# A change to a kernel

A Trainium2 kernel in Tile for eight cores. Each change is traced through the code before it is run; then its result is given, and at the end why.

## The inputs

From the reference program:

~~~python
kernel_name = 'mk_xattn_ffn_d1_seqx_r4_cd7249'
~~~

The reference program's inputs, by name, type and shape, before any split over the cores:

~~~text
x: bfloat16 [64, 128, 256]
ctx_1024: bfloat16 [64, 128, 256]
L0_xattn_Wq: bfloat16 [256, 256]
L0_xattn_bq: bfloat16 [256]
L0_xattn_Wk: bfloat16 [256, 256]
L0_xattn_bk: bfloat16 [256]
L0_xattn_Wv: bfloat16 [256, 256]
L0_xattn_bv: bfloat16 [256]
L0_xattn_Wo: bfloat16 [256, 256]
L0_xattn_bo: bfloat16 [256]
L0_ffn_kernel_router_DE: bfloat16 [256, 8]
L0_ffn_kernel_gating_EDF: bfloat16 [8, 256, 512]
L0_ffn_kernel_up_EDF: bfloat16 [8, 256, 512]
L0_ffn_kernel_down_EFD: bfloat16 [8, 512, 256]
~~~

## The kernel

This version passes the check below.

~~~python
import concourse.tile as tile
import concourse.bass as bass
from concourse import mybir
from concourse.ap import dram_disjoint_views
from concourse.libnrt import PhysicalAddress, logical_to_physical_core_id, get_dma_mask_from_physical
from concourse.masks import make_identity
BF = mybir.dt.bfloat16
F32 = mybir.dt.float32
I32 = mybir.dt.int32
U32 = mybir.dt.uint32
AF = mybir.ActivationFunctionType
ALU = mybir.AluOpType
AX = mybir.AxisListType
ET = mybir.EngineType
NH = 2
T = 4
TOK = T * 128
NE = 8
NB = (2 * TOK + NE * 127) // 128
XW = 129
BIG = 1 << 20
def input_shard_spec():
    s = (("core_a", "core_b", "hbm"), None, None)
    return {"x": s, "ctx_1024": s}
def kernel(tc, ins, outs):
    nc = tc.nc
    out = outs[0]
    ov = out.rearrange("(r b) s d -> s r b d", r=8)
    groups = [list(range(8))]
    with (
        tc.sbuf_pool(name="cst", bufs=1) as cst,
        tc.tile_pool(name="dr", bufs=1, space=bass.MemoryType.DRAM) as dr,
        tc.sbuf_pool(name="wk", bufs=2) as wk,
        tc.psum_pool(name="pss", bufs=3) as pss,
        tc.psum_pool(name="psm", bufs=3) as psm,
        tc.psum_pool(name="psg", bufs=1) as psg,
    ):
        rcv = [cst.tile([128, 8, T, 256], BF, name=f"rcv{h}") for h in range(NH)]
        res = [cst.tile([128, T, 256], BF, name=f"res{h}") for h in range(NH)]
        with tc.collective(replica_groups=groups, shared_outs=[r[:] for r in rcv], sems=NH) as cc:
            build(tc, nc, ins, ov, cst, dr, wk, pss, psm, psg, rcv, res, cc)
def build(tc, nc, ins, ov, cst, dr, wk, pss, psm, psg, rcv, res, cc):
    V, S, G, P, SP = nc.vector, nc.scalar, nc.gpsimd, nc.tensor, nc.sync
    pid = SP.partition_id()
    x_sb, c_sb = [], []
    for h in range(NH):
        xt = cst.tile([128, T, 256], BF, name=f"x{h}")
        ct = cst.tile([128, T, 256], BF, name=f"c{h}")
        x_sb.append(xt)
        c_sb.append(ct)
    def load_xc(h):
        SP.dma_start(out=x_sb[h][:], in_=ins["x"][h * T:(h + 1) * T].rearrange("b s d -> s b d"))
        S.dma_start(out=c_sb[h][:], in_=ins["ctx_1024"][h * T:(h + 1) * T].rearrange("b s d -> s b d"))
    load_xc(0)
    Wq = cst.tile([128, 2, 256], BF, name="Wq")
    Wk = cst.tile([128, 2, 256], BF, name="Wk")
    Wv = cst.tile([128, 2, 256], BF, name="Wv")
    WoX = cst.tile([128, 2, 264], BF, name="WoX")
    IWr = cst.tile([128, 2, 264], BF, name="IWr")
    for t_, n_ in ((Wq, "L0_xattn_Wq"), (Wk, "L0_xattn_Wk"), (Wv, "L0_xattn_Wv")):
        SP.dma_start(out=t_[:], in_=ins[n_].rearrange("(k p) n -> p k n", p=128))
    brow = cst.tile([8, 128], BF, name="brow")
    for i, n_ in enumerate(("bq", "bk", "bo")):
        S.dma_start(out=brow[2 * i:2 * i + 2, :], in_=ins["L0_xattn_" + n_].rearrange("(m p) -> m p", p=128))
    bvb = cst.tile([128, 256], BF, name="bvb")
    S.dma_start(out=bvb[:], in_=ins["L0_xattn_bv"][:].partition_broadcast(128))
    SP.dma_start(out=WoX[:, :, 0:256], in_=ins["L0_xattn_Wo"].rearrange("(k p) n -> p k n", p=128))
    Wr = cst.tile([128, 2, 8], BF, name="Wr")
    S.dma_start(out=Wr[:], in_=ins["L0_ffn_kernel_router_DE"].rearrange("(k p) n -> p k n", p=128))
    cpad = cst.tile([128, 264], BF, name="cpad")
    V.memset(cpad[:], 0.0)
    S.dma_start(out=cpad[0:1, 0:256], in_=ins["L0_xattn_bo"].rearrange("(o n) -> o n", o=1))
    for h in range(1, NH):
        load_xc(h)
    Wg = cst.tile([128, NE * 1024], BF, name="Wg")
    Wu = cst.tile([128, NE * 1024], BF, name="Wu")
    Wd = cst.tile([128, NE * 1024], BF, name="Wd")
    for e in range(NE):
        for w, n_, k in ((Wg, "kernel_gating_EDF", 2), (Wu, "kernel_up_EDF", 2), (Wd, "kernel_down_EFD", 4)):
            SP.dma_start(
                out=w[:, e * 1024:(e + 1) * 1024].rearrange("p (k n) -> p k n", k=k),
                in_=ins["L0_ffn_" + n_][e].rearrange("(k p) n -> p k n", p=128),
            )
    ident = cst.tile([128, 128], BF, name="ident")
    make_identity(nc, ident[:])
    ones = cst.tile([128, 128], BF, name="ones")
    V.memset(ones[:], 1.0)
    tri = cst.tile([128, 128], BF, name="tri")
    G.affine_select(out=tri[:], in_=ones[:], pattern=[[1, 128]], compare_op=ALU.is_gt, fill=0.0, base=0, channel_multiplier=-1)
    onesel = cst.tile([128, 128], BF, name="onesel")
    V.memset(onesel[:], 0.0)
    V.memset(onesel[0:1, :], 1.0)
    V.memset(onesel[32:33, :], 1.0)
    def iota_f(name, shape, pattern, base, cm):
        ti = cst.tile(shape, I32, name=name + "_i")
        G.iota(ti[:], pattern=pattern, base=base, channel_multiplier=cm)
        tf = cst.tile(shape, F32, name=name)
        V.tensor_copy(tf[:], ti[:])
        return tf
    mhalf = cst.tile([128, 1], F32, name="mhalf")
    G.memset(mhalf[:], -0.5)
    pi = cst.tile([128, 1], I32, name="pi")
    G.iota(pi[:], pattern=[[0, 1]], base=0, channel_multiplier=1)
    par = cst.tile([128, 1], I32, name="par")
    V.tensor_scalar(out=par[:], in0=pi[:], scalar1=4, scalar2=1, op0=ALU.logical_shift_right, op1=ALU.bitwise_and)
    modd = cst.tile([128, 1], F32, name="modd")
    V.tensor_copy(modd[:], par[:])
    meven = cst.tile([128, 1], F32, name="meven")
    V.tensor_scalar(out=meven[:], in0=modd[:], scalar1=-1.0, scalar2=1.0, op0=ALU.mult, op1=ALU.add)
    iota8 = iota_f("iota8", [128, 1, 8], [[0, 1], [1, 8]], 0, 0)
    ebase = iota_f("ebase", [128, 1, 8], [[0, 1], [TOK, 8]], 0, 0)
    jrow = iota_f("jrow", [128, NB], [[1, NB]], 0, 0)
    b128 = iota_f("b128", [128, 1, T], [[0, 1], [128, T]], 0, 0)
    pcol = iota_f("pcol", [128, 1], [[0, 1]], 0, 1)
    bps = psm.tile([128, 8], BF, name="mm")
    P.transpose(bps[:, 0:6], brow[0:6, :], ident[0:6, 0:6])
    bcol = cst.tile([128, 6], F32, name="bcol")
    V.tensor_copy(bcol[:], bps[:, 0:6])
    V.memset(IWr[:], 0.0)
    for k in range(2):
        V.tensor_copy(IWr[:, k, k * 128:(k + 1) * 128], ident[:])
        V.tensor_copy(IWr[:, k, 256:264], Wr[:, k, :])
    bob = cst.tile([128, 2, 128], BF, name="bob")
    for k in range(2):
        V.tensor_scalar(out=bob[:, k, :], in0=ones[:], scalar1=bcol[:, 4 + k:5 + k], scalar2=None, op0=ALU.mult)
    sp_ = psm.tile([128, 16], F32, name="mm")
    for k in range(2):
        P.matmul(sp_[:, 0:8], lhsT=ones[:], rhs=Wr[:, k, :], start=(k == 0), stop=(k == 1))
    for k in range(2):
        P.matmul(sp_[:, 8:16], lhsT=bob[:, k, :], rhs=Wr[:, k, :], start=(k == 0), stop=(k == 1))
    csum = cst.tile([128, 1, 8], F32, name="csum")
    V.tensor_copy(csum[:, 0, :], sp_[:, 0:8])
    br = cst.tile([128, 8], F32, name="br")
    V.tensor_copy(br[:], sp_[:, 8:16])
    V.tensor_copy(cpad[0:1, 256:264], br[0:1, :])
    brh = cst.tile([128, 8], BF, name="brh")
    V.tensor_copy(brh[:], br[:])
    V.tensor_tensor(out=cpad[32:33, 256:264], in0=br[32:33, :], in1=brh[32:33, :], op=ALU.subtract)
    wot = psm.tile([128, 2, 256], BF, name="mm")
    for kd in range(2):
        for m in range(2):
            P.transpose(wot[:, kd, m * 128:(m + 1) * 128], WoX[:, m, kd * 128:(kd + 1) * 128], ident[:])
    WoT = cst.tile([128, 2, 256], BF, name="WoT")
    V.tensor_copy(WoT[:], wot[:])
    mps = psm.tile([128, 2, 8], F32, name="mm")
    for m in range(2):
        for kd in range(2):
            P.matmul(mps[:, m, :], lhsT=WoT[:, kd, m * 128:(m + 1) * 128], rhs=Wr[:, kd, :], start=(kd == 0), stop=(kd == 1))
    MLO = cst.tile([128, 2, 8], BF, name="MLO")
    V.tensor_copy(WoX[:, :, 256:264], mps[:])
    V.tensor_tensor(out=MLO[:], in0=mps[:], in1=WoX[:, :, 256:264], op=ALU.subtract)
    NROW = NE * TOK + NB * 128
    xg_d = [nc.dram_tensor(f"xgd{h}", [NROW, XW], I32, kind="Internal") for h in range(NH)]
    y_d = [nc.dram_tensor(f"yd{h}", [2 * TOK, 256], BF, kind="Internal") for h in range(NH)]
    def scatter(key, **kw):
        i = G.indirect_dma_start(**kw)
        tc.declare_no_dep(i.ins, group=key, reason="the index lists of these scatters are disjoint")
        tc.add_to_no_dep_group(key, i.ins)
        return i
    zt = cst.tile([128, XW * 8], I32, name="zt")
    G.memset(zt[:], 0)
    xr, Vaug = [], []
    for h in range(NH):
        xg2 = xg_d[h][:].rearrange("(q p a) c -> q p (a c)", p=128, a=1)
        nfull = NROW // 1024
        for q in range(0, nfull):
            SP.dma_start(
                out=xg_d[h][q * 1024:(q + 1) * 1024, :].rearrange("(p a) c -> p (a c)", a=8), in_=zt[:]
            )
        rem_ = NROW - nfull * 1024
        if rem_:
            a = rem_ // 128
            SP.dma_start(
                out=xg_d[h][nfull * 1024:, :].rearrange("(p a) c -> p (a c)", a=a), in_=zt[:, 0:a * XW]
            )
        t_ = cst.tile([128, T, 2, XW], I32, name=f"xr{h}")
        G.iota(t_[:, :, :, 128], pattern=[[256, T], [1, 2]], base=0, channel_multiplier=2)
        xr.append(t_)
        va = cst.tile([128, T, 16, 17], BF, name=f"va{h}")
        G.memset(va[:], 1.0)
        Vaug.append(va)
    x2L = [cst.tile([128, T, 264], F32, name=f"x2L{h}") for h in range(NH)]
    mv2 = [cst.tile([128, T, 2], F32, name=f"mvb{h}") for h in range(NH)]
    rs2 = [cst.tile([128, T], F32, name=f"rsb{h}") for h in range(NH)]
    wts = [cst.tile([128, T, 2], F32, name=f"wts{h}") for h in range(NH)]
    recs = [cst.tile([128, T, 16], F32, name=f"recs{h}") for h in range(NH)]
    def attention(h):
        st = wk.tile([128, T, 6], F32, name="st")
        mv = wk.tile([128, T, 2], F32, name="mv")
        rs = wk.tile([128, T], F32, name="rs")
        nm = wk.tile([128, T], F32, name="nm")
        for t in range(T):
            V.bn_stats(out=st[:, t, :], in_=x_sb[h][:, t, :])
            V.bn_aggr(out=mv[:, t, :], in_=st[:, t, :])
        G.tensor_scalar(out=rs[:], in0=mv[:, :, 1], scalar1=1e-5, scalar2=None, op0=ALU.add)
        G.tensor_tensor(out=rs[:], in0=rs[:], in1=mhalf[:, 0:1].to_broadcast([128, T]), op=ALU.pow)
        V.scalar_tensor_tensor(out=nm[:], in0=mv[:, :, 0], scalar=-1.0, in1=rs[:], op0=ALU.mult, op1=ALU.mult)
        xn = wk.tile([128, T, 256], BF, name="xn")
        for t in range(T):
            V.tensor_scalar(out=xn[:, t, :], in0=x_sb[h][:, t, :], scalar1=rs[:, t:t + 1], scalar2=nm[:, t:t + 1], op0=ALU.mult, op1=ALU.add)
        def tp(src, name, eng):
            ps = psm.tile([128, 2, TOK], BF, name="mm")
            for t in range(T):
                for k in range(2):
                    P.transpose(ps[:, k, t * 128:(t + 1) * 128], src[:, t, k * 128:(k + 1) * 128], ident[:])
            o = wk.tile([128, 2, TOK], BF, name=name)
            if eng is S:
                S.copy(o[:], ps[:])
            else:
                V.tensor_copy(o[:], ps[:])
            return o
        cT = tp(c_sb[h], "cT", S)
        xnT = tp(xn, "xnT", V)
        KT = wk.tile([128, 2, TOK], BF, name="KT")
        for m in range(2):
            ps = psm.tile([128, TOK], F32, name="mm")
            for k in range(2):
                P.matmul(ps[:], lhsT=Wk[:, k, m * 128:(m + 1) * 128], rhs=cT[:, k, :], start=(k == 0), stop=(k == 1))
            S.activation(KT[:, m, :], ps[:], AF.Identity, bias=bcol[:, 2 + m:3 + m])
        Qm = wk.tile([128, 2, T, 2, 128], BF, name="Qm")
        for m in range(2):
            ps = psm.tile([128, TOK], F32, name="mm")
            for k in range(2):
                P.matmul(ps[:], lhsT=Wq[:, k, m * 128:(m + 1) * 128], rhs=xnT[:, k, :], start=(k == 0), stop=(k == 1))
            qt = wk.tile([128, T, 128], BF, name="qt")
            S.activation(qt[:].rearrange("p t q -> p (t q)"), ps[:], AF.Identity, bias=bcol[:, m:m + 1])
            V.tensor_scalar(out=Qm[:, m, :, 0, :], in0=qt[:], scalar1=meven[:], scalar2=None, op0=ALU.mult)
            V.tensor_scalar(out=Qm[:, m, :, 1, :], in0=qt[:], scalar1=modd[:], scalar2=None, op0=ALU.mult)
        va = Vaug[h]
        for t in range(0, T, 2):
            ps = psm.tile([128, 2, 256], F32, name="mm")
            for u in range(2):
                for k in range(2):
                    P.matmul(ps[:, u, :], lhsT=cT[:, k, (t + u) * 128:(t + u + 1) * 128], rhs=Wv[:, k, :], start=(k == 0), stop=(k == 1))
            for u in range(2):
                V.tensor_tensor(out=va[:, t + u, :, 0:16], in0=ps[:, u, :].rearrange("p (a b) -> p a b", b=16), in1=bvb[:].rearrange("p (a b) -> p a b", b=16), op=ALU.add)
        xT = tp(x_sb[h], "xT", S)
        for t in range(T):
            E_ = wk.tile([128, 4, 2, 2, 128], BF, name="E_")
            sg = [pss.tile([128, 2, 2, 128], F32, name="sc") for g in range(4)] if False else None
            tiles = []
            for g in range(4):
                s_ps = pss.tile([128, 2, 2, 128], F32, name="sc")
                for m in range(2):
                    P.matmul(
                        s_ps[:, m, :, :], lhsT=KT[32 * g:32 * g + 32, m, t * 128:(t + 1) * 128],
                        rhs=Qm[32 * g:32 * g + 32, m, t, :, :], start=True, stop=True, tile_position=(32 * g, 0),
                    )
                S.activation(E_[:, g], s_ps[:], AF.Exp, scale=0.25)
            o_ps = psm.tile([128, 16, 17], F32, name="mm")
            for hd in range(16):
                m, g, pr = hd // 8, (hd % 8) // 2, hd % 2
                P.matmul(o_ps[:, hd, :], lhsT=E_[:, g, m, pr, :], rhs=va[:, t, hd, :], start=True, stop=True)
            rec = recs[h][:, t, :]
            V.reciprocal(rec, o_ps[:, :, 16])
            ob = wk.tile([128, 16, 16], BF, name="ob")
            V.tensor_tensor(out=ob[:], in0=o_ps[:, :, 0:16], in1=rec.unsqueeze(2).to_broadcast([128, 16, 16]), op=ALU.mult)
            ops = psm.tile([128, 2, 128], BF, name="mm")
            for k in range(2):
                P.transpose(ops[:, k, :], ob[:, 8 * k:8 * k + 8, :].rearrange("p a b -> p (a b)"), ident[:])
            oT = wk.tile([128, 2, 128], BF, name="oT")
            V.tensor_copy(oT[:], ops[:])
            x2p = psm.tile([128, 264], F32, name="mm")
            for k in range(2):
                P.matmul(x2p[:], lhsT=xT[:, k, t * 128:(t + 1) * 128], rhs=IWr[:, k, :], start=(k == 0), stop=False)
            P.matmul(x2p[:], lhsT=onesel[:], rhs=cpad[:], start=False, stop=False)
            for k in range(2):
                P.matmul(x2p[:], lhsT=oT[:, k, :], rhs=WoX[:, k, :], start=False, stop=False)
            for k in range(2):
                P.matmul(x2p[:, 256:264], lhsT=oT[:, k, :], rhs=MLO[:, k, :], start=False, stop=(k == 1))
            S.copy(x2L[h][:, t, :], x2p[:])
            st2 = wk.tile([128, 6], F32, name="st2")
            V.bn_stats(out=st2[:], in_=x2L[h][:, t, 0:256])
            V.bn_aggr(out=mv2[h][:, t, :], in_=st2[:])
            nm2 = wk.tile([128, 1], F32, name="nm2")
            G.tensor_scalar(out=rs2[h][:, t:t + 1], in0=mv2[h][:, t, 1:2], scalar1=1e-5, scalar2=None, op0=ALU.add)
            G.tensor_tensor(out=rs2[h][:, t:t + 1], in0=rs2[h][:, t:t + 1], in1=mhalf[:], op=ALU.pow)
            V.scalar_tensor_tensor(out=nm2[:], in0=mv2[h][:, t, 0:1], scalar=-1.0, in1=rs2[h][:, t:t + 1], op0=ALU.mult, op1=ALU.mult)
            xrb = xr[h][:].bitcast(BF)
            V.tensor_scalar(out=xrb[:, t, 0, 0:256], in0=x2L[h][:, t, 0:256], scalar1=rs2[h][:, t:t + 1], scalar2=nm2[:], op0=ALU.mult, op1=ALU.add)
            G.tensor_copy(xr[h][:, t, 1, 0:128], xr[h][:, t, 0, 0:128])
    def b3(ap, n):
        return ap.unsqueeze(2).to_broadcast([128, T, n])
    blk = []
    def router(h):
        f = lambda n, sh=(128, T, 8), d=F32: wk.tile(list(sh), d, name=n)
        L, A = f("L"), f("A")
        V.tensor_tensor(out=A[:], in0=csum[:].to_broadcast([128, T, 8]), in1=b3(mv2[h][:, :, 0], 8), op=ALU.mult)
        V.tensor_tensor(out=L[:], in0=x2L[h][:, :, 256:264], in1=A[:], op=ALU.subtract)
        V.tensor_tensor(out=L[:], in0=L[:], in1=b3(rs2[h][:], 8), op=ALU.mult)
        top, ix = f("top"), f("ix", d=U32)
        for t in range(T):
            V.max(out=top[:, t, :], in_=L[:, t, :])
            V.max_index(out=ix[:, t, :], in_max=top[:, t, :], in_values=L[:, t, :])
        ixf = f("ixf", (128, T, 2))
        V.tensor_copy(ixf[:], ix[:, :, 0:2])
        oh = [f("oh0"), f("oh1")]
        for k in range(2):
            V.tensor_tensor(out=oh[k][:], in0=iota8[:].to_broadcast([128, T, 8]), in1=b3(ixf[:, :, k], 8), op=ALU.is_equal)
        M = f("M", d=BF)
        V.tensor_tensor(out=M[:], in0=oh[0][:], in1=oh[1][:], op=ALU.add)
        rp = psm.tile([128, 2, T, 8], F32, name="mm")
        P.matmul(rp[:, 0, :, :], lhsT=tri[:], rhs=M[:], start=True, stop=False)
        for j in range(1, T):
            P.matmul(rp[:, 0, j:T, :], lhsT=ones[:], rhs=M[:, 0:T - j, :], start=False, stop=(j == T - 1))
        for t in range(T):
            P.matmul(rp[:, 1, 0, :], lhsT=ones[:], rhs=M[:, t, :], start=(t == 0), stop=(t == T - 1), skip_group_check=True)
        R = f("R")
        V.tensor_tensor(out=R[:], in0=rp[:, 0, :, :], in1=ebase[:].to_broadcast([128, T, 8]), op=ALU.add)
        n = f("n", (128, 8))
        V.tensor_copy(n[:], rp[:, 1, 0, :])
        idx = cst.tile([128, 2, T], I32, name=f"idx{h}")
        for k in range(2):
            V.tensor_tensor(out=A[:], in0=R[:], in1=oh[k][:], op=ALU.mult)
            idf = f("idf", (128, T))
            V.tensor_reduce(out=idf[:], in_=A[:], axis=AX.X, op=ALU.add)
            V.tensor_copy(idx[:, k, :], idf[:])
        for t in range(T):
            for k in range(2):
                scatter(
                    f"sx{h}", out=xg_d[h][:], out_offset=bass.IndirectOffsetOnAxis(ap=idx[:, k, t:t + 1], axis=0),
                    in_=xr[h][:, t, k, :], in_offset=None, bounds_check=NE * TOK - 1, oob_is_err=False,
                )
        nb4 = f("nb4", (128, 8, T))
        V.tensor_tensor(out=nb4[:], in0=n[:].unsqueeze(2).to_broadcast([128, 8, T]), in1=b128[:].to_broadcast([128, 8, T]), op=ALU.is_gt)
        nb = f("nb", (128, 8))
        V.tensor_reduce(out=nb[:], in_=nb4[:], axis=AX.X, op=ALU.add)
        C = f("C", (128, 1, 8))
        V.tensor_tensor_scan(out=C[:, 0, :], data0=nb[:], data1=nb[:], initial=0.0, op0=ALU.add, op1=ALU.bypass)
        le = f("le", (128, NB, 8))
        bj = lambda ap: ap.unsqueeze(2).to_broadcast([128, NB, 8])
        V.tensor_tensor(out=le[:], in0=C[:].to_broadcast([128, NB, 8]), in1=bj(jrow[:]), op=ALU.is_le)
        ej = f("ej", (128, NB))
        V.tensor_reduce(out=ej[:], in_=le[:], axis=AX.X, op=ALU.add)
        le2 = f("le2", (128, NB, 8))
        V.tensor_tensor(out=le2[:], in0=le[:], in1=nb[:].unsqueeze(1).to_broadcast([128, NB, 8]), op=ALU.mult)
        cx = f("cx", (128, NB))
        V.tensor_reduce(out=cx[:], in_=le2[:], axis=AX.X, op=ALU.add)
        bjv = f("bjv", (128, NB))
        V.tensor_tensor(out=bjv[:], in0=jrow[:], in1=cx[:], op=ALU.subtract)
        V.tensor_scalar(out=bjv[:], in0=bjv[:], scalar1=128.0, scalar2=None, op0=ALU.mult)
        tab = cst.tile([128, 2, NB], I32, name=f"tab{h}")
        rowf = f("rowf", (128, NB))
        V.scalar_tensor_tensor(out=rowf[:], in0=ej[:], scalar=float(TOK), in1=bjv[:], op0=ALU.mult, op1=ALU.add)
        V.tensor_copy(tab[:, 0, :], rowf[:])
        ef = f("ef", (128, NB))
        V.tensor_scalar(out=ef[:], in0=ej[:], scalar1=7.0, scalar2=1024.0, op0=ALU.min, op1=ALU.mult)
        V.tensor_copy(tab[:, 1, :], ef[:])
        V.tensor_tensor(out=le[:], in0=iota8[:].to_broadcast([128, NB, 8]), in1=bj(ej[:]), op=ALU.is_equal)
        V.tensor_tensor(out=le[:], in0=le[:], in1=n[:].unsqueeze(1).to_broadcast([128, NB, 8]), op=ALU.mult)
        nj = f("nj", (128, NB))
        V.tensor_reduce(out=nj[:], in_=le[:], axis=AX.X, op=ALU.add)
        V.tensor_tensor(out=nj[:], in0=nj[:], in1=bjv[:], op=ALU.subtract)
        val = cst.tile([128, NB], I32, name=f"val{h}")
        V.tensor_scalar(out=val[:], in0=nj[:], scalar1=pcol[:], scalar2=None, op0=ALU.is_gt)
        des = cst.tile([128, NB], I32, name=f"des{h}")
        G.memset(des[:], BIG)
        blk.append((tab, val, des))
        ex = f("ex")
        V.tensor_tensor(out=ex[:], in0=top[:], in1=b3(top[:, :, 0], 8), op=ALU.subtract)
        S.activation(ex[:], ex[:], AF.Exp)
        sm = f("sm", (128, T))
        V.tensor_reduce(out=sm[:], in_=ex[:], axis=AX.X, op=ALU.add)
        V.reciprocal(sm[:], sm[:])
        d = f("d", (128, T))
        V.tensor_tensor(out=d[:], in0=ex[:, :, 1], in1=ex[:, :, 0], op=ALU.subtract)
        V.tensor_tensor(out=d[:], in0=d[:], in1=sm[:], op=ALU.mult)
        S.activation(d[:], d[:], AF.Exp)
        V.tensor_scalar(out=d[:], in0=d[:], scalar1=1.0, scalar2=None, op0=ALU.add)
        V.reciprocal(wts[h][:, :, 0], d[:])
        V.tensor_scalar(out=wts[h][:, :, 1], in0=wts[h][:, :, 0], scalar1=-1.0, scalar2=1.0, op0=ALU.mult, op1=ALU.add)
    def moe(h):
        tab, val, des = blk[h]
        for j in range(NB):
            rr = nc.values_load(tab[0:1, 0, j:j + 1], engines=(ET.SP,), min_val=0, max_val=NROW - 128, skip_runtime_bounds_check_because="row comes from block counts bounded by the token count")
            er = nc.values_load(tab[0:1, 1, j:j + 1], engines=(ET.PE,), min_val=0, max_val=7 * 1024, skip_runtime_bounds_check_because="clamped to the last expert")
            xg = wk.tile([128, XW], I32, name="xg", bufs=3)
            SP.dma_start(out=xg[:], in_=xg_d[h][bass.ds(rr, 128), :])
            V.copy_predicated(des[:, j:j + 1], val[:, j:j + 1], xg[:, 128:129])
            xb = xg[:].bitcast(BF)
            tp_ = psm.tile([128, 2, 128], BF, name="mm")
            for k in range(2):
                P.transpose(tp_[:, k, :], xb[:, k * 128:(k + 1) * 128], ident[:])
            xgT = wk.tile([128, 2, 128], BF, name="xgT")
            V.tensor_copy(xgT[:], tp_[:])
            gp = psg.tile([128, 4, 128], F32, name="gp")
            up = psg.tile([128, 4, 128], F32, name="up")
            for ps, w in ((gp, Wg), (up, Wu)):
                for m in range(4):
                    for k in range(2):
                        P.matmul(ps[:, m, :], lhsT=w[:, bass.ds(er + (k * 512 + m * 128), 128)], rhs=xgT[:, k, :], start=(k == 0), stop=(k == 1))
            sl = wk.tile([128, 4, 128], BF, name="sl")
            S.activation(sl[:], gp[:], AF.Silu)
            hT = wk.tile([128, 4, 128], BF, name="hT")
            V.tensor_tensor(out=hT[:], in0=up[:], in1=sl[:], op=ALU.mult)
            yp = psm.tile([128, 256], F32, name="mm")
            for k in range(4):
                P.matmul(yp[:], lhsT=hT[:, k, :], rhs=Wd[:, bass.ds(er + k * 256, 256)], start=(k == 0), stop=(k == 3))
            ys = wk.tile([128, 256], BF, name="ys", bufs=3)
            S.copy(ys[:], yp[:])
            scatter(
                f"sy{h}", out=y_d[h][:], out_offset=bass.IndirectOffsetOnAxis(ap=des[:, j:j + 1], axis=0),
                in_=ys[:], in_offset=None, bounds_check=2 * TOK - 1, oob_is_err=False,
            )
    def finish(h):
        yv = y_d[h][:].rearrange("(t p k) d -> p t (k d)", p=128, k=2)
        yc = wk.tile([128, T, 2, 256], BF, name="yc")
        SP.dma_start(out=yc[:].rearrange("p t k d -> p t (k d)"), in_=yv)
        for t in range(T):
            tmp = wk.tile([128, 256], F32, name="tmp")
            V.scalar_tensor_tensor(out=tmp[:], in0=yc[:, t, 0, :], scalar=wts[h][:, t, 0:1], in1=x2L[h][:, t, 0:256], op0=ALU.mult, op1=ALU.add)
            V.scalar_tensor_tensor(out=res[h][:, t, :], in0=yc[:, t, 1, :], scalar=wts[h][:, t, 1:2], in1=tmp[:], op0=ALU.mult, op1=ALU.add)
        for arm in tc.SwitchCoreId([ET.Pool]):
            me = arm.logical % 8
            here = int(arm) % 128
            if me == 0:
                cc.wait_entry_barrier(synchronizes=[rcv[h][:]])
                tot = 0
                for r in range(1, 8):
                    ph = logical_to_physical_core_id(arm.logical + r, arm.node_id_4)
                    tot += bin(get_dma_mask_from_physical(ph, here)).count("1")
                cc.wait_inc(cc.sems[h], tot, acquire=[rcv[h][:]])
            else:
                dst = logical_to_physical_core_id(arm.logical - me, arm.node_id_4)
                pa = PhysicalAddress.from_phys(dst, node_id=arm.node_id_4)
                cc.remote_dma(rcv[h][:, me], res[h][:], remote_sem=cc.sems[h], pid=pa.pnc, routing_id=pa.rid, dma_engine_mask=get_dma_mask_from_physical(here, dst))
        SP.dma_start(out=ov[:, 0, h * T:(h + 1) * T, :], in_=res[h][:])
        for t in range(T):
            SP.dma_start(out=ov[:, 1:8, h * T + t, :], in_=rcv[h][:, 1:8, t, :], cond=(pid < 1), cond_hint=True)
    for h in range(NH):
        attention(h)
        router(h)
    for h in range(NH):
        moe(h)
        finish(h)
~~~

## The check

Each version is built for the chip and then run in the instruction-level simulator with its race detector on. The run must end, and the outputs must be finite and agree with the reference within bounds. A version can fail by a data race, a semaphore race, a deadlock, NaN or inf, wrong values, a read of memory that it has not written, or a refusal by the build. The simulator fills memory that was never written with NaN and refuses most reads of bytes that still belong to an earlier tile. Tile gives a tile its slot at its first write; tiles of one tag take their slots in the order in which the code first writes them, while other ready work may be reordered; a deadlock over slots is found when the kernel is built. The race detector takes semaphore waits and drains, with what follows from them, as order. Queue order serves between TensorE's matmuls and transposes, except in the row-tile case below; on another engine it does not order a compute instruction's write after an earlier compute instruction's read, whatever the distance. It also counts as data races, when nothing orders them, two engines on one PSUM bank and 32-partition quadrant, reads included; two matmuls from different row tiles of one tiling mode into one bank and quadrant; and two Pool instructions in which different Q7 cores both read or both write the same 16 partitions, the cores being counted from each operand's start partition. A wait on an engine's compute instruction covers its earlier compute instructions. Most reads of SBUF or PSUM bytes last written under another tensor's name are refused, padding included.

## Change 1, to the kernel above

~~~diff
--- before.py
+++ after.py
@@ -1,7 +1,6 @@
 import concourse.tile as tile
 import concourse.bass as bass
 from concourse import mybir
-from concourse.ap import dram_disjoint_views
 from concourse.libnrt import PhysicalAddress, logical_to_physical_core_id, get_dma_mask_from_physical
 from concourse.masks import make_identity
 BF = mybir.dt.bfloat16
@@ -16,7 +15,9 @@
 T = 4
 TOK = T * 128
 NE = 8
-NB = (2 * TOK + NE * 127) // 128
+ND = (2 * TOK - NE) // 128
+NB = NE + ND
+WC = 3072
 XW = 129
 BIG = 1 << 20
 def input_shard_spec():
@@ -31,15 +32,14 @@
         tc.sbuf_pool(name="cst", bufs=1) as cst,
         tc.tile_pool(name="dr", bufs=1, space=bass.MemoryType.DRAM) as dr,
         tc.sbuf_pool(name="wk", bufs=2) as wk,
-        tc.psum_pool(name="pss", bufs=3) as pss,
-        tc.psum_pool(name="psm", bufs=3) as psm,
-        tc.psum_pool(name="psg", bufs=1) as psg,
+        tc.psum_pool(name="pss", bufs=4) as pss,
+        tc.psum_pool(name="psm", bufs=4) as psm,
     ):
         rcv = [cst.tile([128, 8, T, 256], BF, name=f"rcv{h}") for h in range(NH)]
         res = [cst.tile([128, T, 256], BF, name=f"res{h}") for h in range(NH)]
         with tc.collective(replica_groups=groups, shared_outs=[r[:] for r in rcv], sems=NH) as cc:
-            build(tc, nc, ins, ov, cst, dr, wk, pss, psm, psg, rcv, res, cc)
-def build(tc, nc, ins, ov, cst, dr, wk, pss, psm, psg, rcv, res, cc):
+            build(tc, nc, ins, ov, cst, dr, wk, pss, psm, rcv, res, cc)
+def build(tc, nc, ins, ov, cst, dr, wk, pss, psm, rcv, res, cc):
     V, S, G, P, SP = nc.vector, nc.scalar, nc.gpsimd, nc.tensor, nc.sync
     pid = SP.partition_id()
     x_sb, c_sb = [], []
@@ -72,13 +72,11 @@
     S.dma_start(out=cpad[0:1, 0:256], in_=ins["L0_xattn_bo"].rearrange("(o n) -> o n", o=1))
     for h in range(1, NH):
         load_xc(h)
-    Wg = cst.tile([128, NE * 1024], BF, name="Wg")
-    Wu = cst.tile([128, NE * 1024], BF, name="Wu")
-    Wd = cst.tile([128, NE * 1024], BF, name="Wd")
+    We = cst.tile([128, NE, WC], BF, name="We")
     for e in range(NE):
-        for w, n_, k in ((Wg, "kernel_gating_EDF", 2), (Wu, "kernel_up_EDF", 2), (Wd, "kernel_down_EFD", 4)):
+        for o, n_, k in ((0, "kernel_gating_EDF", 2), (1024, "kernel_up_EDF", 2), (2048, "kernel_down_EFD", 4)):
             SP.dma_start(
-                out=w[:, e * 1024:(e + 1) * 1024].rearrange("p (k n) -> p k n", k=k),
+                out=We[:, e, o:o + 1024].rearrange("p (k n) -> p k n", k=k),
                 in_=ins["L0_ffn_" + n_][e].rearrange("(k p) n -> p k n", p=128),
             )
     ident = cst.tile([128, 128], BF, name="ident")
@@ -109,8 +107,8 @@
     V.tensor_scalar(out=meven[:], in0=modd[:], scalar1=-1.0, scalar2=1.0, op0=ALU.mult, op1=ALU.add)
     iota8 = iota_f("iota8", [128, 1, 8], [[0, 1], [1, 8]], 0, 0)
     ebase = iota_f("ebase", [128, 1, 8], [[0, 1], [TOK, 8]], 0, 0)
-    jrow = iota_f("jrow", [128, NB], [[1, NB]], 0, 0)
-    b128 = iota_f("b128", [128, 1, T], [[0, 1], [128, T]], 0, 0)
+    jrow = iota_f("jrow", [128, ND], [[1, ND]], 0, 0)
+    b128 = iota_f("b128", [128, 1, T - 1], [[0, 1], [128, T - 1]], 128, 0)
     pcol = iota_f("pcol", [128, 1], [[0, 1]], 0, 1)
     bps = psm.tile([128, 8], BF, name="mm")
     P.transpose(bps[:, 0:6], brow[0:6, :], ident[0:6, 0:6])
@@ -149,7 +147,7 @@
     MLO = cst.tile([128, 2, 8], BF, name="MLO")
     V.tensor_copy(WoX[:, :, 256:264], mps[:])
     V.tensor_tensor(out=MLO[:], in0=mps[:], in1=WoX[:, :, 256:264], op=ALU.subtract)
-    NROW = NE * TOK + NB * 128
+    NROW = NE * TOK + (ND + 1) * 128
     xg_d = [nc.dram_tensor(f"xgd{h}", [NROW, XW], I32, kind="Internal") for h in range(NH)]
     y_d = [nc.dram_tensor(f"yd{h}", [2 * TOK, 256], BF, kind="Internal") for h in range(NH)]
     def scatter(key, **kw):
@@ -157,22 +155,8 @@
         tc.declare_no_dep(i.ins, group=key, reason="the index lists of these scatters are disjoint")
         tc.add_to_no_dep_group(key, i.ins)
         return i
-    zt = cst.tile([128, XW * 8], I32, name="zt")
-    G.memset(zt[:], 0)
     xr, Vaug = [], []
     for h in range(NH):
-        xg2 = xg_d[h][:].rearrange("(q p a) c -> q p (a c)", p=128, a=1)
-        nfull = NROW // 1024
-        for q in range(0, nfull):
-            SP.dma_start(
-                out=xg_d[h][q * 1024:(q + 1) * 1024, :].rearrange("(p a) c -> p (a c)", a=8), in_=zt[:]
-            )
-        rem_ = NROW - nfull * 1024
-        if rem_:
-            a = rem_ // 128
-            SP.dma_start(
-                out=xg_d[h][nfull * 1024:, :].rearrange("(p a) c -> p (a c)", a=a), in_=zt[:, 0:a * XW]
-            )
         t_ = cst.tile([128, T, 2, XW], I32, name=f"xr{h}")
         G.iota(t_[:, :, :, 128], pattern=[[256, T], [1, 2]], base=0, channel_multiplier=2)
         xr.append(t_)
@@ -184,7 +168,8 @@
     rs2 = [cst.tile([128, T], F32, name=f"rsb{h}") for h in range(NH)]
     wts = [cst.tile([128, T, 2], F32, name=f"wts{h}") for h in range(NH)]
     recs = [cst.tile([128, T, 16], F32, name=f"recs{h}") for h in range(NH)]
-    def attention(h):
+    QKV = [None] * NH
+    def prep(h):
         st = wk.tile([128, T, 6], F32, name="st")
         mv = wk.tile([128, T, 2], F32, name="mv")
         rs = wk.tile([128, T], F32, name="rs")
@@ -235,18 +220,46 @@
             for u in range(2):
                 V.tensor_tensor(out=va[:, t + u, :, 0:16], in0=ps[:, u, :].rearrange("p (a b) -> p a b", b=16), in1=bvb[:].rearrange("p (a b) -> p a b", b=16), op=ALU.add)
         xT = tp(x_sb[h], "xT", S)
-        for t in range(T):
-            E_ = wk.tile([128, 4, 2, 2, 128], BF, name="E_")
-            sg = [pss.tile([128, 2, 2, 128], F32, name="sc") for g in range(4)] if False else None
-            tiles = []
-            for g in range(4):
-                s_ps = pss.tile([128, 2, 2, 128], F32, name="sc")
-                for m in range(2):
+        QKV[h] = (KT, Qm, xT)
+    def scores_fast(h, t):
+        KT, Qm, xT = QKV[h]
+        E_ = wk.tile([128, 4, 2, 2, 128], BF, name="E_")
+        for g in range(4):
+            s_ps = pss.tile([128, 512], F32, name="sc")
+            for m in range(2):
+                P.matmul(
+                    s_ps[:, m * 256:(m + 1) * 256], lhsT=KT[32 * g:32 * g + 32, m, t * 128:(t + 1) * 128],
+                    rhs=Qm[32 * g:32 * g + 32, m, t, :, :], start=True, stop=True, tile_position=(32 * g, 0),
+                )
+            S.activation(E_[:, g].rearrange("p a b c -> p (a b c)"), s_ps[:], AF.Exp, scale=0.25)
+        return E_
+    def scores_max(h, t):
+        KT, Qm, xT = QKV[h]
+        E_ = wk.tile([128, 4, 2, 2, 128], BF, name="E_")
+        for g in range(4):
+            s_ps = pss.tile([128, 512], F32, name="sc")
+            for m in range(2):
+                for pr in range(2):
                     P.matmul(
-                        s_ps[:, m, :, :], lhsT=KT[32 * g:32 * g + 32, m, t * 128:(t + 1) * 128],
-                        rhs=Qm[32 * g:32 * g + 32, m, t, :, :], start=True, stop=True, tile_position=(32 * g, 0),
+                        s_ps[:, (2 * m + pr) * 128:(2 * m + pr + 1) * 128], lhsT=Qm[32 * g:32 * g + 32, m, t, pr, :],
+                        rhs=KT[32 * g:32 * g + 32, m, t * 128:(t + 1) * 128], start=True, stop=True, tile_position=(32 * g, 0),
                     )
-                S.activation(E_[:, g], s_ps[:], AF.Exp, scale=0.25)
+            mx = wk.tile([128, 4], F32, name="mx")
+            V.tensor_reduce(out=mx[:], in_=s_ps[:].rearrange("p (a b) -> p a b", b=128), axis=AX.X, op=ALU.max)
+            V.tensor_scalar(out=mx[:], in0=mx[:], scalar1=-0.25, scalar2=None, op0=ALU.mult)
+            Eq = wk.tile([128, 4, 128], BF, name="Eq")
+            for i in range(4):
+                S.activation(Eq[:, i, :], s_ps[:, i * 128:(i + 1) * 128], AF.Exp, scale=0.25, bias=mx[:, i:i + 1])
+            et = psm.tile([128, 4, 128], BF, name="mm")
+            for i in range(4):
+                P.transpose(et[:, i, :], Eq[:, i, :], ident[:])
+            V.tensor_copy(E_[:, g].rearrange("p a b c -> p (a b c)"), et[:].rearrange("p a b -> p (a b)"))
+        return E_
+    def attention(h, scores):
+        KT, Qm, xT = QKV[h]
+        va = Vaug[h]
+        for t in range(T):
+            E_ = scores(h, t)
             o_ps = psm.tile([128, 16, 17], F32, name="mm")
             for hd in range(16):
                 m, g, pr = hd // 8, (hd % 8) // 2, hd % 2
@@ -279,6 +292,22 @@
             xrb = xr[h][:].bitcast(BF)
             V.tensor_scalar(out=xrb[:, t, 0, 0:256], in0=x2L[h][:, t, 0:256], scalar1=rs2[h][:, t:t + 1], scalar2=nm2[:], op0=ALU.mult, op1=ALU.add)
             G.tensor_copy(xr[h][:, t, 1, 0:128], xr[h][:, t, 0, 0:128])
+    def guard(h):
+        ok = wk.tile([128, T * 16], F32, name="ok")
+        rv_ = recs[h][:].rearrange("p t a -> p (t a)")
+        V.tensor_scalar(out=ok[:], in0=rv_, scalar1=1e-30, scalar2=None, op0=ALU.is_ge)
+        V.scalar_tensor_tensor(out=ok[:], in0=rv_, scalar=1e30, in1=ok[:], op0=ALU.is_le, op1=ALU.mult)
+        oks = wk.tile([128, 1], F32, name="oks")
+        V.tensor_reduce(out=oks[:], in_=ok[:], axis=AX.X, op=ALU.add)
+        okb = wk.tile([128, 1], BF, name="okb")
+        V.tensor_copy(okb[:], oks[:])
+        fp = psm.tile([128, 1], F32, name="mm")
+        P.matmul(fp[:], lhsT=ones[:], rhs=okb[:], start=True, stop=True)
+        bad = cst.tile([128, 1], I32, name=f"bad{h}")
+        V.tensor_scalar(out=bad[:], in0=fp[:], scalar1=128.0 * T * 16 - 0.5, scalar2=None, op0=ALU.is_lt)
+        flag = nc.values_load(bad[0:1, 0:1], min_val=0, max_val=1, skip_runtime_bounds_check_because="result of a comparison")
+        with tc.If(flag > 0):
+            attention(h, scores_max)
     def b3(ap, n):
         return ap.unsqueeze(2).to_broadcast([128, T, n])
     blk = []
@@ -321,40 +350,38 @@
                     f"sx{h}", out=xg_d[h][:], out_offset=bass.IndirectOffsetOnAxis(ap=idx[:, k, t:t + 1], axis=0),
                     in_=xr[h][:, t, k, :], in_offset=None, bounds_check=NE * TOK - 1, oob_is_err=False,
                 )
-        nb4 = f("nb4", (128, 8, T))
-        V.tensor_tensor(out=nb4[:], in0=n[:].unsqueeze(2).to_broadcast([128, 8, T]), in1=b128[:].to_broadcast([128, 8, T]), op=ALU.is_gt)
+        val = cst.tile([128, NB], I32, name=f"val{h}")
+        V.tensor_scalar(out=val[:, 0:NE], in0=n[:], scalar1=pcol[:], scalar2=None, op0=ALU.is_gt)
+        des = cst.tile([128, NB], I32, name=f"des{h}")
+        G.memset(des[:], BIG)
+        nb4 = f("nb4", (128, 8, T - 1))
+        V.tensor_tensor(out=nb4[:], in0=n[:].unsqueeze(2).to_broadcast([128, 8, T - 1]), in1=b128[:].to_broadcast([128, 8, T - 1]), op=ALU.is_gt)
         nb = f("nb", (128, 8))
         V.tensor_reduce(out=nb[:], in_=nb4[:], axis=AX.X, op=ALU.add)
         C = f("C", (128, 1, 8))
         V.tensor_tensor_scan(out=C[:, 0, :], data0=nb[:], data1=nb[:], initial=0.0, op0=ALU.add, op1=ALU.bypass)
-        le = f("le", (128, NB, 8))
-        bj = lambda ap: ap.unsqueeze(2).to_broadcast([128, NB, 8])
-        V.tensor_tensor(out=le[:], in0=C[:].to_broadcast([128, NB, 8]), in1=bj(jrow[:]), op=ALU.is_le)
-        ej = f("ej", (128, NB))
+        sh = (128, ND, 8)
+        le = f("le", sh)
+        bj = lambda ap: ap.unsqueeze(2).to_broadcast(list(sh))
+        V.tensor_tensor(out=le[:], in0=C[:].to_broadcast(list(sh)), in1=bj(jrow[:]), op=ALU.is_le)
+        ej = f("ej", (128, ND))
         V.tensor_reduce(out=ej[:], in_=le[:], axis=AX.X, op=ALU.add)
-        le2 = f("le2", (128, NB, 8))
-        V.tensor_tensor(out=le2[:], in0=le[:], in1=nb[:].unsqueeze(1).to_broadcast([128, NB, 8]), op=ALU.mult)
-        cx = f("cx", (128, NB))
+        le2 = f("le2", sh)
+        V.tensor_tensor(out=le2[:], in0=le[:], in1=nb[:].unsqueeze(1).to_broadcast(list(sh)), op=ALU.mult)
+        cx = f("cx", (128, ND))
         V.tensor_reduce(out=cx[:], in_=le2[:], axis=AX.X, op=ALU.add)
-        bjv = f("bjv", (128, NB))
-        V.tensor_tensor(out=bjv[:], in0=jrow[:], in1=cx[:], op=ALU.subtract)
+        bjv = f("bjv", (128, ND))
+        V.scalar_tensor_tensor(out=bjv[:], in0=jrow[:], scalar=1.0, in1=cx[:], op0=ALU.add, op1=ALU.subtract)
         V.tensor_scalar(out=bjv[:], in0=bjv[:], scalar1=128.0, scalar2=None, op0=ALU.mult)
-        tab = cst.tile([128, 2, NB], I32, name=f"tab{h}")
-        rowf = f("rowf", (128, NB))
-        V.scalar_tensor_tensor(out=rowf[:], in0=ej[:], scalar=float(TOK), in1=bjv[:], op0=ALU.mult, op1=ALU.add)
-        V.tensor_copy(tab[:, 0, :], rowf[:])
-        ef = f("ef", (128, NB))
-        V.tensor_scalar(out=ef[:], in0=ej[:], scalar1=7.0, scalar2=1024.0, op0=ALU.min, op1=ALU.mult)
-        V.tensor_copy(tab[:, 1, :], ef[:])
-        V.tensor_tensor(out=le[:], in0=iota8[:].to_broadcast([128, NB, 8]), in1=bj(ej[:]), op=ALU.is_equal)
-        V.tensor_tensor(out=le[:], in0=le[:], in1=n[:].unsqueeze(1).to_broadcast([128, NB, 8]), op=ALU.mult)
-        nj = f("nj", (128, NB))
+        tab = cst.tile([128, 2, ND], I32, name=f"tab{h}")
+        V.scalar_tensor_tensor(out=tab[:, 0, :], in0=ej[:], scalar=float(TOK), in1=bjv[:], op0=ALU.mult, op1=ALU.add)
+        V.tensor_scalar(out=tab[:, 1, :], in0=ej[:], scalar1=7.0, scalar2=None, op0=ALU.min)
+        V.tensor_tensor(out=le[:], in0=iota8[:].to_broadcast(list(sh)), in1=bj(ej[:]), op=ALU.is_equal)
+        V.tensor_tensor(out=le[:], in0=le[:], in1=n[:].unsqueeze(1).to_broadcast(list(sh)), op=ALU.mult)
+        nj = f("nj", (128, ND))
         V.tensor_reduce(out=nj[:], in_=le[:], axis=AX.X, op=ALU.add)
         V.tensor_tensor(out=nj[:], in0=nj[:], in1=bjv[:], op=ALU.subtract)
-        val = cst.tile([128, NB], I32, name=f"val{h}")
-        V.tensor_scalar(out=val[:], in0=nj[:], scalar1=pcol[:], scalar2=None, op0=ALU.is_gt)
-        des = cst.tile([128, NB], I32, name=f"des{h}")
-        G.memset(des[:], BIG)
+        V.tensor_scalar(out=val[:, NE:NB], in0=nj[:], scalar1=pcol[:], scalar2=None, op0=ALU.is_gt)
         blk.append((tab, val, des))
         ex = f("ex")
         V.tensor_tensor(out=ex[:], in0=top[:], in1=b3(top[:, :, 0], 8), op=ALU.subtract)
@@ -371,37 +398,61 @@
         V.tensor_scalar(out=wts[h][:, :, 1], in0=wts[h][:, :, 0], scalar1=-1.0, scalar2=1.0, op0=ALU.mult, op1=ALU.add)
     def moe(h):
         tab, val, des = blk[h]
-        for j in range(NB):
-            rr = nc.values_load(tab[0:1, 0, j:j + 1], engines=(ET.SP,), min_val=0, max_val=NROW - 128, skip_runtime_bounds_check_because="row comes from block counts bounded by the token count")
-            er = nc.values_load(tab[0:1, 1, j:j + 1], engines=(ET.PE,), min_val=0, max_val=7 * 1024, skip_runtime_bounds_check_because="clamped to the last expert")
-            xg = wk.tile([128, XW], I32, name="xg", bufs=3)
-            SP.dma_start(out=xg[:], in_=xg_d[h][bass.ds(rr, 128), :])
-            V.copy_predicated(des[:, j:j + 1], val[:, j:j + 1], xg[:, 128:129])
-            xb = xg[:].bitcast(BF)
+        xv = xg_d[h][0:NE * TOK, :].rearrange("(e r) c -> r e c", e=NE)
+        xs = []
+        HE = NE // 2
+        for q in range(2):
+            xg = wk.tile([128, HE, XW], I32, name="xs")
+            SP.dma_start(out=xg[:], in_=xv[0:128, q * HE:(q + 1) * HE, :])
+            V.copy_predicated(des[:, q * HE:(q + 1) * HE], val[:, q * HE:(q + 1) * HE], xg[:, :, 128])
+            for i in range(HE):
+                xs.append((xg[:, i, :], We[:, q * HE + i, :]))
+        def block(j, xg, w):
+            xb = xg.bitcast(BF)
             tp_ = psm.tile([128, 2, 128], BF, name="mm")
             for k in range(2):
                 P.transpose(tp_[:, k, :], xb[:, k * 128:(k + 1) * 128], ident[:])
-            xgT = wk.tile([128, 2, 128], BF, name="xgT")
+            xgT = wk.tile([128, 2, 128], BF, name="xgT", bufs=3)
             V.tensor_copy(xgT[:], tp_[:])
-            gp = psg.tile([128, 4, 128], F32, name="gp")
-            up = psg.tile([128, 4, 128], F32, name="up")
-            for ps, w in ((gp, Wg), (up, Wu)):
+            gp = pss.tile([128, 512], F32, name="sc")
+            up = pss.tile([128, 512], F32, name="sc")
+            for ps, o in ((gp, 0), (up, 1024)):
                 for m in range(4):
                     for k in range(2):
-                        P.matmul(ps[:, m, :], lhsT=w[:, bass.ds(er + (k * 512 + m * 128), 128)], rhs=xgT[:, k, :], start=(k == 0), stop=(k == 1))
-            sl = wk.tile([128, 4, 128], BF, name="sl")
+                        P.matmul(ps[:, m * 128:(m + 1) * 128], lhsT=w[:, o + k * 512 + m * 128:o + k * 512 + m * 128 + 128], rhs=xgT[:, k, :], start=(k == 0), stop=(k == 1))
+            sl = wk.tile([128, 512], BF, name="sl", bufs=3)
             S.activation(sl[:], gp[:], AF.Silu)
-            hT = wk.tile([128, 4, 128], BF, name="hT")
-            V.tensor_tensor(out=hT[:], in0=up[:], in1=sl[:], op=ALU.mult)
+            hT = wk.tile([128, 4, 128], BF, name="hT", bufs=3)
+            V.tensor_tensor(out=hT[:].rearrange("p a b -> p (a b)"), in0=up[:], in1=sl[:], op=ALU.mult)
+            return j, hT, w
+        def down(j, hT, w):
             yp = psm.tile([128, 256], F32, name="mm")
             for k in range(4):
-                P.matmul(yp[:], lhsT=hT[:, k, :], rhs=Wd[:, bass.ds(er + k * 256, 256)], start=(k == 0), stop=(k == 3))
-            ys = wk.tile([128, 256], BF, name="ys", bufs=3)
+                P.matmul(yp[:], lhsT=hT[:, k, :], rhs=w[:, 2048 + k * 256:2048 + (k + 1) * 256], start=(k == 0), stop=(k == 3))
+            ys = wk.tile([128, 256], BF, name="ys", bufs=4)
             S.copy(ys[:], yp[:])
             scatter(
                 f"sy{h}", out=y_d[h][:], out_offset=bass.IndirectOffsetOnAxis(ap=des[:, j:j + 1], axis=0),
                 in_=ys[:], in_offset=None, bounds_check=2 * TOK - 1, oob_is_err=False,
             )
+        prev = None
+        for j in range(NB):
+            if j < NE:
+                cur = block(j, *xs[j])
+            else:
+                i = j - NE
+                rr = nc.values_load(tab[0:1, 0, i:i + 1], engines=(ET.SP,), min_val=0, max_val=NROW - 128, skip_runtime_bounds_check_because="row comes from block counts bounded by the token count")
+                er = nc.values_load(tab[0:1, 1, i:i + 1], engines=(ET.SP,), min_val=0, max_val=7, skip_runtime_bounds_check_because="clamped to the last expert")
+                xg = wk.tile([128, XW], I32, name="xg", bufs=3)
+                SP.dma_start(out=xg[:], in_=xg_d[h][bass.ds(rr, 128), :])
+                V.copy_predicated(des[:, j:j + 1], val[:, j:j + 1], xg[:, 128:129])
+                wd = wk.tile([128, 1, WC], BF, name="wd", bufs=2)
+                SP.dma_start(out=wd[:], in_=We[:, bass.ds(er, 1), :])
+                cur = block(j, xg[:], wd[:, 0, :])
+            if prev is not None:
+                down(*prev)
+            prev = cur
+        down(*prev)
     def finish(h):
         yv = y_d[h][:].rearrange("(t p k) d -> p t (k d)", p=128, k=2)
         yc = wk.tile([128, T, 2, 256], BF, name="yc")
@@ -427,9 +478,14 @@
         SP.dma_start(out=ov[:, 0, h * T:(h + 1) * T, :], in_=res[h][:])
         for t in range(T):
             SP.dma_start(out=ov[:, 1:8, h * T + t, :], in_=rcv[h][:, 1:8, t, :], cond=(pid < 1), cond_hint=True)
-    for h in range(NH):
-        attention(h)
-        router(h)
+    prep(0)
+    attention(0, scores_fast)
+    prep(1)
+    guard(0)
+    router(0)
+    attention(1, scores_fast)
+    guard(1)
+    router(1)
     for h in range(NH):
         moe(h)
         finish(h)
~~~

### Trace

1. The diff in order.
 - The `dram_disjoint_views` import goes. `ND = 7`, `NB = 15`, `WC = 3072`.
 - PSUM pools become `pss` 4 and `psm` 4; `psg` goes.
 - `Wg/Wu/Wd` become `We [128, 8, 3072]`.
 - `jrow` is 7 long; `b128` holds 128, 256, 384.
 - `NROW` becomes 4096 + 8·128 = 5120.
 - `zt` and every zero-fill DMA into `xg_d` are removed.
 - Attention splits into `prep`, `scores_fast`, `scores_max` and `attention`; `guard` adds a `tc.If`.
 - The router tables change. `moe` has 8 static and 7 dynamic blocks, new tiles `xs` and `wd`, and a delayed `down`.
 - The call order is interleaved.

2. PSUM: do 4 + 4 banks fit? The tag "mm" has tiles up to `[128, 2, TOK]` in BF, which is 2048 bytes, one bank. The tag "sc" has `[128, 512]` F32, one bank. Eight banks in all, exactly the size.

3. SBUF needs adding in bytes, small tiles rounded to 32.
 - `cst`: rcv 32768, res 4096, x/c 8192, Wq/Wk/Wv 3072, WoX/IWr 2112, brow/bvb/Wr/cpad 1344, `We` 49152, four masks 1024, small columns and iotas 512, bob/csum/br/brh/WoT/MLO 1664, xr 8256, va 4352, x2L 8448, statistics 704, and bad/idx/tab/val/des 512. Sum 126208.
 - `wk` with two buffers: prep 15552, E_/mx/Eq 5152, ob/oT/st2/nm2 1088, guard 320, router 1984, `xs` 2080, `wd` 6144, yc/tmp 5120. Sum 37440, doubled 74880.
 - Three or four buffers: xg 1632, xgT 1536, sl 3072, hT 3072, ys 2048. Sum 11360.
 - Total 212448. The Trainium skill on SBUF leaves about 208 KiB. It fits by about 400 bytes, which is thin.

4. Is the block arithmetic right? The first 128 rows of each expert are static blocks 0 to 7, with `val[:, 0:NE]` testing n > p. Extra blocks per expert count n > 128, 256, 384. With all eight experts used, extras total at most (1024 − 8)//128 = 7; with two experts at 512 they total 6. So ND suffices. Take n = 130 for expert 0 and no other expert above 128: C is all 1. At j = 0, ej = 0, cx = 0, bjv = 128, row 128, nj = 2, so two valid rows. At j = 1, ej = 8, cx = 1, bjv = 128, row 4224, nj = −128, nothing valid. At j = 6 with no extras, row = 4096 + 7·128 = 4992 = NROW − 128. In bounds.

5. Slots in `moe`: can the delayed `down` lock? `wd` of block j is last read in `down(j)`, issued after `block(j+1)`. `wd(j+2)` takes its slot later in code order, with two buffers. `hT` has three buffers and two live. Each `block` takes two of four "sc" slots, freed by Silu and the multiply. `xs` takes two slots for eight blocks, and the second half's `xs` waits for the first half's. No cycle.

6. Are KT, Qm and xT alive in `guard`? Each is allocated once per `prep` under two buffers. `prep(1)` takes the second slot, so `guard(0)` still finds half 0. Inside the If, `attention` rewrites x2L, mv2, xr and recs, all written earlier by the fast path, so a skipped branch leaves valid data. `bad` comes from sums of 64 per partition, exact in BF; 8192 is not below 8191.5, so good data skips the branch.

7. Row tiles: could two `g` values meet in one bank? Each g takes its own "sc" tile, and both m halves share one row tile. Reuse of a slot follows the Exp that read it. `scores_max` writes four slices from a single row tile. Closed by the tile release.

8. New operands: `xg[:, :, 128]` is `[128, 4]` I32 in SBUF for `copy_predicated`, matching the `des` and `val` slices. `We[:, bass.ds(er, 1), :]` is an SBUF-to-SBUF DMA stepping within the partition; dim 0 stays the partition. Legal by the Trainium skill's DMA page on dim 0.

9. Who now writes the rows of `xg_d` that are read? The only writers left are the `sx{h}` scatters, one row per (token, choice), 1024 rows among the 4096 expert rows, at e·512 + rank. The read `SP.dma_start(out=xg[:], in_=xv[0:128, q * HE:(q + 1) * HE, :])` takes rows 0 to 127 of every expert. Counts sum to 1024 over eight experts, so unless all are exactly 128 or more, some expert has fewer and its tail rows were never written. Likewise the dynamic reads: a trip past the last extra block starts at row 4096 or above, where `bounds_check=NE * TOK - 1` lets no scatter land. A partly filled extra block also has unwritten rows. Previously `zt` zeroed all 5120 rows.

10. Are those reads harmless? The bytes come in as NaN fill. The integer column 128 is masked by `val`, so `des` stays BIG. The data columns go through `xb = xg.bitcast(BF)` into `P.transpose`, then the gate and up matmuls, Silu, the multiply and `down`. If the transpose moves values, NaN stays in its token column through gate and up, and in its own row in `yp`. The scatter drops that row, since BIG exceeds 1023, and `y_d` gets only valid rows. So a confined NaN need not reach an output.

11. That confinement concerns outputs only. The check also fails a version for reading memory it has not written, and for NaN. Here `tp_`, `xgT`, `gp`, `sl`, `hT`, `yp` and `ys` all carry NaN for the invalid tokens, on any ordinary routing. No line masks `xg` before `P.transpose`; `val` guards only `des`.

12. Weighing: banks, slots, indices and the If close; SBUF is tight but fits. The removed zero fill is met on every schedule: unwritten DRAM rows enter by the `xs` and `xg` DMAs and become NaN operands in the PE and ScalarE steps. The likely failure is NaN on the way, next a refusal of the unwritten read. A pass remains possible if only outputs are tested, since the scatter's bounds check keeps those rows out.

Verdict before the run: it produces NaN or inf (chance of passing: 36 in 100).

### Result

The version read memory that it had not written, or went out of bounds.

~~~text
concourse.bass_interp.WorkerFailure: Worker process crashed during simulation: 1 (exit code 1), 2 (exit code 1), 3 (exit code 1), 4 (exit code 1), 5 (exit code 1), 6 (exit code 1), 7 (exit code 1), 8 (exit code 1)
Worker 1 raised RuntimeError: Attempt to read data for DRAM tensor xgd0 accessed memory that's partially uninitialized
(The other workers' errors are in this exception's `raised`, and on stderr.)
~~~

## Trying a fix

Step 9 found this fault: `xgd0`, `xg_d` of half 0, is "partially uninitialized" because the change removed the fills of all 5120 rows. The repair tried here writes them before the scatters. Step 3 leaves about 400 bytes, so the zero source borrows the "wd" slots.

~~~diff
--- before.py
+++ after.py
@@ -156,6 +156,12 @@
         tc.add_to_no_dep_group(key, i.ins)
         return i
+    zt = wk.tile([128, XW * 8], I32, name="wd", bufs=2)
+    G.memset(zt[:], 0)
     xr, Vaug = [], []
     for h in range(NH):
+        for q in range(NROW // 1024):
+            SP.dma_start(
+                out=xg_d[h][q * 1024:(q + 1) * 1024, :].rearrange("(p a) c -> p (a c)", a=8), in_=zt[:]
+            )
         t_ = cst.tile([128, T, 2, XW], I32, name=f"xr{h}")
         G.iota(t_[:, :, :, 128], pattern=[[256, T], [1, 2]], base=0, channel_multiplier=2)
~~~

Five fills of 1024 rows cover exactly 5120 rows per half, and the scatters follow them, so every row that `moe` reads is written. The zero tile has 4128 bytes per partition, under the 6144 of "wd", so SBUF does not grow; its slot frees after ten fills, before the first `wd`. The remaining risk is a fault hidden behind the first message, in `guard`'s If or the dynamic SBUF copy; the block arithmetic holds on recount. Chance of passing: 82 in 100.

The patched version passed the check.

The pass confirms that written rows remove the refusal. It does not separate the size of the fill from its place, and the patched version was not run on a chip. The patch cures the fault and gives up one part of the change, the removal of the fills. In the cause, "the fills of all 5120 rows" is false of what was removed: those fills covered 6016 rows, and 5120 is the count after the change.

## Why change 1 failed

The deciding rule is the check's refusal to read memory that the version has not written, which the message confirms. It applies to the read itself, whatever is masked or dropped later. Before the change, the `zt` fills gave every row, padding included, a writer.

Harm on a chip is unclear. `val` keeps `des` at `BIG` for the padding rows and the final scatter drops them.

The trace in hindsight. The cause was found, but the first failure was misnamed: NaN was ranked above the refused read. Step 9 decided it, by asking who still writes the rows of `xg_d`.

Step 9 is false in "Previously `zt` zeroed all 5120 rows": the earlier `NROW` was 4096 + 15 · 128 = 6016, of which 5120 came from five full fills and 896 from the remainder.

Step 10 is false in "The bytes come in as NaN fill": the simulator stopped at the read, so no such bytes reached the transpose. For the same reason step 11 is false in saying that `tp_` to `ys` "all carry NaN", and step 12 in saying that the unwritten rows "become NaN operands in the PE and ScalarE steps". Step 12 is also false in "The likely failure is NaN on the way, next a refusal": the refusal came first.

The 212448-byte sum of step 3 agrees with a build that reached simulation. The patched version zeroes the rows, so no run settles whether NaN would have stayed confined.

To carry over. When a change removes the fill of a scratch tensor, compare the rows that the remaining scatters write with the rows that each read covers, padding and spare blocks included; masking the results later does not make the read itself legal in this check.
